# A change to a kernel

A Trainium2 kernel in raw Bass. Each change is traced through the code before it is run; then its result is given, and at the end why.

## The inputs

From the reference program:

~~~python
kernel_name = 'mk_adaln_d1_jaxref_r4_51b11c'
_drawn_inputs = setup_inputs
def setup_inputs(seed: int=0):
    np.random.seed(seed)
    _w = jnp.asarray
    def _L0_attn_setup():
        import jax, jax.numpy as jnp
        import numpy as np
        EMBED_DIM = 256
        NUM_HEADS = 16
        HEAD_DIM = EMBED_DIM // NUM_HEADS
        key = jax.random.key(seed)
        k1, k2, k3, k4 = jax.random.split(key, 4)
        B, S, D = (2, 512, EMBED_DIM)
        x = jax.random.normal(k1, (B, S, D), dtype=jnp.float32)
        xpos = jax.random.randint(k2, (B, S), 0, 512, dtype=jnp.int32)
        qkv_w = jax.random.normal(k3, (3 * D, D), dtype=jnp.float32) * D ** (-0.5)
        proj_w = jax.random.normal(k4, (D, D), dtype=jnp.float32) * D ** (-0.5)
        proj_b = jnp.zeros((D,), dtype=jnp.float32)
        return {'x': x, 'xpos': xpos, 'qkv_w': qkv_w, 'proj_w': proj_w, 'proj_b': proj_b}
    _L0_attn_in = _L0_attn_setup()
    def _L0_ffn_setup():
        import jax, jax.numpy as jnp
        import numpy as np
        B, T, D, H, R, N = (16, 256, 256, 64, 64, 8)
        key = jax.random.key(seed)
        ks = jax.random.split(key, 8)
        s = lambda k, shape, fan: jax.random.normal(k, shape, jnp.float32) / np.sqrt(fan)
        return {'x': jax.random.normal(ks[0], (B, T, D), jnp.float32), 'W_base': s(ks[1], (D, D), D), 'b_base': jnp.zeros((D,), jnp.float32), 'W_enc': s(ks[2], (N, D, H), D), 'b_enc': jnp.zeros((N, H), jnp.float32), 'W_dec': s(ks[3], (N, H, D), H), 'b_dec': jnp.zeros((N, D), jnp.float32), 'W_down': s(ks[4], (N, D, R), D), 'b_down': jnp.zeros((N, R), jnp.float32), 'W_up': s(ks[5], (N, R, D), R), 'b_up': jnp.zeros((N, D), jnp.float32), 'connected_idx': jnp.arange(N, dtype=jnp.int32)}
    _L0_ffn_in = _L0_ffn_setup()
    _L0_c = _w((lambda *s: np.random.randn(*s).astype(np.float32) * 0.05)(4, 256))
    _L0_wmod = _w((lambda *s: np.random.randn(*s).astype(np.float32) * 0.05)(256, 6 * 256) * 256 ** (-0.5))
    _d = {'L0_attn_x': _L0_attn_in['x'], 'L0_attn_xpos': _L0_attn_in['xpos'], 'L0_attn_qkv_w': _L0_attn_in['qkv_w'], 'L0_attn_proj_w': _L0_attn_in['proj_w'], 'L0_attn_proj_b': _L0_attn_in['proj_b'], 'L0_ffn_W_base': _L0_ffn_in['W_base'], 'L0_ffn_b_base': _L0_ffn_in['b_base'], 'L0_ffn_W_enc': _L0_ffn_in['W_enc'], 'L0_ffn_b_enc': _L0_ffn_in['b_enc'], 'L0_ffn_W_dec': _L0_ffn_in['W_dec'], 'L0_ffn_b_dec': _L0_ffn_in['b_dec'], 'L0_ffn_W_down': _L0_ffn_in['W_down'], 'L0_ffn_b_down': _L0_ffn_in['b_down'], 'L0_ffn_W_up': _L0_ffn_in['W_up'], 'L0_ffn_b_up': _L0_ffn_in['b_up'], 'L0_ffn_connected_idx': _L0_ffn_in['connected_idx'], 'L0_c': _L0_c, 'L0_wmod': _L0_wmod}
    _x0 = _d['L0_attn_x']
    _d['L0_attn_x'] = jax.random.normal(jax.random.fold_in(jax.random.key(seed), 1), (4, 1024, 256), dtype=_x0.dtype)
    del _x0
    return _d
def setup_inputs(seed=0):
    import zlib
    import numpy as np
    out = dict(_drawn_inputs(seed))
    spreads = {'L0_attn_proj_b': (0.0, 0.565),
     'L0_ffn_b_base': (0.0, 0.316),
     'L0_ffn_b_enc': (0.0, 0.1),
     'L0_ffn_b_dec': (0.0, 0.1),
     'L0_ffn_b_down': (0.0, 0.472),
     'L0_ffn_b_up': (0.0, 0.343)}
    factors = {'L0_attn_qkv_w': 2.818, 'L0_attn_proj_w': 2.766}
    for name, (base, spread) in spreads.items():
        noise = np.random.default_rng([zlib.crc32(name.encode()), seed]).standard_normal(out[name].shape)
        drawn = base * np.exp(spread * noise) if base else spread * noise
        out[name] = jnp.asarray(drawn.astype(out[name].dtype))
    for name, factor in factors.items():
        out[name] = (out[name] * factor).astype(out[name].dtype)
    return out
~~~

## The kernel

This version passes the check below. Parts that the changes do not touch are left out, as marked.

~~~python
from collections import Counter, deque
from contextlib import ExitStack
import concourse.bass as bass
from concourse import mybir
F = mybir.dt.float32
R = mybir.dt.float32r
I32 = mybir.dt.int32
U32 = mybir.dt.uint32
ACT = mybir.ActivationFunctionType
ALU = mybir.AluOpType
AX = mybir.AxisListType
NB, T, D = 4, 1024, 256
NH, HD = 16, 16
NE, H = 8, 64
QC = 48
QM = QC + 2
UB = 64
NU = UB * NB
NM = 32 * 8 * NB
EPS = 1e-5
PIECES = {"qk": 2, "v": 2, "proj": 2, "enc": 2, "half": 2, "base": 2, "mid": 2,
          "out": 2}
BANKED = {"modmm", "modT", "modT2", "ln1turn", "qk", "v", "mturn", "oturn", "atturn", "proj", "xturn", "enc", "gsq",
          "half", "base", "select", "mid", "out", "setupa", "setupb", "setupq", "setupc"}
SHORT = {"ln1turn", "mturn", "oturn", "atturn", "xturn", "select", "modT2"}
QUIET = {"oput", "oget", "orec", "osum", "onorm", "wbload", "gates", "ln1load", "ln1s", "ln1n", "prep", "prepb", "xload", "addx", "bn2", "ln2s", "ln2n", "xsq", "xhi", "xsp", "ehi", "elo", "wsplit", "wload", "sbc", "scale", "pick", "fetch"}
BURST = 3
SHARE = (1.2, 1.8, 1.8, 2.4)
LIGHT = 66
LEAD = 48
MB, EB, XB = (0, 1, 2), (3, 4, 5), 6
SEQ = [(gi, c) for gi in range(4 * NB - 3) for c in range(2)]
SEQ += [(4 * NB - 3 + g, c) for c in range(2) for g in range(3)]
LAST = NB - 1
PARTED = (LAST - 1, LAST)
def plan():
    due = {}
    def at(u, *steps):
        due.setdefault(u, []).extend(steps)
# ... lines 40 to 44 left out
    for b in range(NB + 1):
        B = UB * b
# ... lines 47 to 78 left out
def sums(b, th):
    return [("gsq", b, i, th) for i in range(2)] + [("half", b, p, th) for p in range(4)]
def former(b, th):
    return (b, 0) if th else (b - 1, 1)
def before(s):
    if s == ("modT2",):
        return [(("gates", 8), 1)]
    kind, b, a = s[0], s[1], s[2:]
# ... lines 87 to 153 left out
    if kind in ("gsq", "half"):
# ... lines 155 to 171 left out
def units(s, us):
    b, cc, half = s[1:]
    return us / (3.2 if b == LAST and half else 2.8 if b == 0 and not (cc and half) else 4.2)
def parts(b, cc, half):
    hqs = [SEQ.index((4 * b + 2 * cc + i, half)) for i in range(2)]
    return [hq for hq in hqs if hq < NU // 8 - 1]
def copies(gi):
    return [("copy", gi, w, i) for w in (1, 0) for i in range(6)]
def order():
# ... lines 181 to 206 left out
    def come(u):
        for s in due.get(u, ()):
            queue = waiting["short" if s[0] in SHORT else "quiet" if s[0] in QUIET else "long"]
            queue.insert(sum(w[0] == "qk" for w in queue) if s[0] == "qk" else len(queue), s)
    def next_of(queue, u, two=False):
        if queue == "long" and begun:
            return begun.pop()
        for s in waiting[queue]:
            if two and (PIECES.get(s[0], 1) > 2 or s[0] in ("qk", "gsq")):
                continue
            if all(done.get(p, u + 1) + lag <= u for p, lag in before(s)):
                waiting[queue].remove(s)
                return (s, 0) if s[0] in PIECES else s
        return None
    def ready(u):
        return len(begun) + sum(all(done.get(p, u + 1) + lag <= u for p, lag in before(s)) for s in waiting["long"])
    def put(s, u):
        out.append(s)
        step, p = s if isinstance(s[0], tuple) else (s, 0)
        if p + 1 < PIECES.get(step[0], 1):
            if step[0] in QUIET:
                put((step, p + 1), u)
            else:
                begun.append((step, p + 1))
            return
        done[step] = u
        if step[0] == "qk" and step[3] == 1:
            moving.extend(copies(4 * step[1] + step[2]))
    def maximum():
        nonlocal m
        if m < NM:
            out.append(("M", m))
            m += 1
            if m % 32 == 0:
                out.append(("mmax", m // 32 - 1))
                done[("mmax", m // 32 - 1)] = out[-3][1] if out[-3][0] == "E" else at / 4
                waiting["short"].insert(0, ("mturn", m // 32 - 1))
# ... lines 244 to 264 left out
    def alone_long(u, credit):
        for _ in range(credit):
            s = next_of("long", u)
            if s:
                put(s, u)
# ... lines 270 to 286 left out
    def weigh(w, u):
        out.append(("PV", w))
        done[("PV", w)] = u
        if w % 8 == 7 and w < NU - 1:
            hq = w // 8
            b, g = divmod(SEQ[hq][0], 4)
            part = (b, g // 2, SEQ[hq][1])
            last = hq == parts(*part)[-1]
            waiting["quiet"][:0] = [("oput", hq)] + [(k, *part) for k in ("oget", "orec", "osum", "onorm") if last]
# ... lines 296 to 315 left out
        held = any(s[0] in ("orec", "osum", "onorm") and (s[2:] == (1, 1) or ("oget", *s[1:]) in done)
                   for s in waiting["quiet"])
# ... lines 318 to 354 left out
    while begun:
        put(begun.pop(), NU)
    q = LAST
    def now(*steps):
        for s in steps:
            if s not in done:
                out.extend([(s, p) for p in range(PIECES[s[0]])] if s[0] in PIECES else [s])
    def fill(s, *pieces):
        out.extend((s, p) for p in pieces)
# ... lines 364 to 375 left out
    now(("xturn", q, 2), ("xturn", q, 3), ("xhi", q, 2), ("xhi", q, 3))
    now(("gsq", q, 0, 0), ("gsq", q, 1, 0))
    fill(base[0], 0)
    now(("xsq", q, 1), ("xsp", q, 2), ("xsp", q, 3))
    now(("enc", q, 4), ("ehi", q, 4), ("enc", q, 5), ("ehi", q, 5), ("elo", q, 4), ("enc", q, 6), ("ehi", q, 6),
        ("elo", q, 5), ("enc", q, 7), ("ehi", q, 7), ("elo", q, 6), ("elo", q, 7))
    fill(base[0], 1)
    for i in range(2):
        for p in range(3):
            fill(first[1][p], i)
    now(("gsq", q, 0, 1), ("gsq", q, 1, 1), first[1][3], ("pick", q))
    fill(base[1], 0)
    now(("select", q), ("fetch", q))
    fill(base[1], 1)
    for k in (2, 3):
        fill(base[k], 0, 1)
    now(("mid", q, 0), ("mid", q, 1), *(("out", q, k) for k in range(4)))
    return out
class Steps:
    def __init__(self):
        self.list, self.nth, self.turn = order(), {}, {}
        kinds, uses, at = Counter(), Counter(), {}
        begun, unfinished, burst = False, set(), -1
        for n, s in enumerate(self.list):
            s, piece = s if isinstance(s[0], tuple) else (s, 0)
            if s in self.turn and s[0] in PIECES:
                at[self.turn[s][0]] = n
            if s[0] in PIECES and piece == PIECES[s[0]] - 1:
                unfinished.discard(s)
            if s[0] == "projc":
                s = ("proj", *s[1:])
            if s in self.nth:
                continue
            kinds[s[0]] += 1
            self.nth[s] = kinds[s[0]]
            begun = begun or s[0] == "M"
            if s[0] == "E" and kinds["M"] == NM:
                bank = min(range(5), key=lambda x: at.get(x, -1))
            elif s[0] == "E":
                bank = min(EB, key=lambda x: at.get(x, -1))
                burst = n
            elif s[0] == "M":
                bank = s[1] % 5 if s[1] < LEAD else min(MB, key=lambda x: at.get(x, -1))
                burst = n
            elif s[0] in BANKED:
                late = kinds["PV"] == NU
                taken = {self.turn[x][0] for x in unfinished}
                free = range(7)
                if begun and not late:
                    free = ((5, 6) if not kinds["E"] or kinds["M"] == NM else
                            (XB,) if s[0] not in SHORT and at.get(XB, -1) < burst else
                            MB + EB if unfinished or at.get(XB, -1) > burst else MB + EB + (XB,))
                bank = min((i for i in free if i not in taken), key=lambda x: at.get(x, -1))
                if s[0] in PIECES:
                    unfinished.add(s)
            else:
                continue
            at[bank] = n
            self.turn[s] = (bank, uses[bank])
            uses[bank] += 1
class Link:
    def __init__(self, sem):
        self.sem, self.n = sem, 0
    def up(self):
        self.n += 1
        return self.sem, 1
    def now(self):
        return self.sem, self.n
class Waits:
    def __init__(self, e):
        self.e, self.seen = e, {}
    def wait_ge(self, sem, n):
        if n > self.seen.get(id(sem), 0):
            self.seen[id(sem)] = n
            self.e.wait_ge(sem, n)
def adaln_block(nc, x, wqkvT, wpT, pb, wbase, bbase, wenc, benc, bencc, wdec, wdecT, bdecT,
                wdown, bdown, wup, bup, cidx, cT, wmod, consts, out):
    ctx = ExitStack()
    with ctx:
        def sb(name, shape, dt=F):
            return ctx.enter_context(nc.sbuf_tensor(name, shape, dt))
        def sem(name):
            return ctx.enter_context(nc.semaphore(name))
        pM = ctx.enter_context(nc.psum_tensor("pM", [128, 3, 512], F))
        pE = ctx.enter_context(nc.psum_tensor("pE", [128, 3, 512], F))
        pO = ctx.enter_context(nc.psum_tensor("pO", [128, 512], F))
        pX = ctx.enter_context(nc.psum_tensor("pX", [128, 512], F))
        modd = nc.dram_tensor("modd", [NB, 6 * D], F, kind="Internal").ap()
        outs = nc.dram_tensor("outs", [2, 2, 128, 512], F, kind="Internal").ap()
        wsum = nc.dram_tensor("wsum", [8, 512], F, kind="Internal").ap()
        QO = sb("QO", [128, 3, 2, T], R)
        KO = sb("KO", [128, 3, 2, T], R)
        V = sb("V", [128, 2, 8, NH, HD + 1])
        P = sb("P", [128, 3, 4, 512])
# ... lines 470 to 472 left out
        AT = sb("AT", [128, 2, T])
        asum = sb("asum", [128, 512])
        orow = sb("orow", [128, 32])
        xin = sb("xin", [128, 2, D])
        h1T = sb("h1T", [128, 2, T])
        h2f = sb("h2f", [128, 2, 512])
        h2h = sb("h2h", [128, 2, T], R)
# ... lines 480 to 502 left out
        modT = sb("modT", [128, 4, NB])
# ... lines 504 to 548 left out
        be = asum[:, 0:32].rearrange("p (a b) -> p a b", a=4)
        bbr = mT[:, :, :].rearrange("p a b -> p (a b)")
        Alast = xin[:, :, :].rearrange("p a b -> p (a b)").rearrange("p (t n) -> p t n", t=4)
        modr = AT[0:NB, :, :].rearrange("p a b -> p (a b)")
        c8 = junk[:, 32:32 + 2 * NB]
        pf = P[0:2, 0, :, :].rearrange("p b n -> p (b n)")
        wenc_s, wbg = h2f, junkx[:, :].rearrange("p (c n) -> p c n", c=2)
        x_tiles = x.rearrange("b (t p) d -> b p t d", p=128)
        out_tiles = out.rearrange("b (t p) d -> b p t d", p=128)
        wmod_c = wmod.rearrange("(c p) n -> p c n", p=128)
        S = Steps()
        nth, turn = S.nth, S.turn
        s_full = [sem(f"full{i}") for i in range(7)]
        s_free = [sem(f"free{i}") for i in range(7)]
        s_pv = sem("pv")
        s_sgexp, s_hi, s_osb, s_xsq = (sem(n) for n in ("sgexp", "hi", "osb", "xsq"))
        s_sg, s_modT, s_gates, s_zero = (sem(n) for n in ("sg", "modT", "gates", "zero"))
        s_mv1, s_xn0, s_mxc, s_mv2, s_XL = (sem(n) for n in ("mv1", "xn0", "mxc", "mv2", "XL"))
        s_be, s_bT, s_nbe, s_pl, s_pick, s_idx, s_vlink = (
            sem(n) for n in ("be", "bT", "nbe", "pl", "pick", "idx", "vlink"))
        s_rsum, s_at = sem("rsum"), sem("at")
        s_Hf, s_Hh, s_Hl, s_HL, s_Xh, s_Xl = (sem(n) for n in ("Hf", "Hh", "Hl", "HLd", "Xh", "Xl"))
        s_fill, s_rs1, s_xn, s_mhl, s_rs2, s_X = (sem(n) for n in ("fill", "rs1", "xn", "mhl", "rs2", "X"))
        s_modT2, s_sbc, s_wd = (sem(n) for n in ("modT2", "sbc", "wd"))
        s_hh, s_hl, s_hL, s_wen, s_wdn, s_wdL = (
            sem(n) for n in ("hh", "hl", "hL", "wen", "wdn", "wdL"))
        s_wpg, s_wbg, s_x2, s_xone, s_wug, s_plink = (sem(n) for n in ("wpg", "wbg", "x2", "xone", "wug", "plink"))
        d_cst, d_cT, d_wmod0, d_wmod1, d_wqkv, d_kone, d_modd = (
            sem("d_" + n) for n in ("cst", "cT", "wmod0", "wmod1", "wqkv", "kone", "modd"))
        d_xin0 = [sem(f"d_xin{k}") for k in range(4)]
        d_xin, d_bc, d_sel, d_wd, d_wdn, d_wb, d_wp, d_outs = (
            sem("d_" + n) for n in ("xin", "bc", "sel", "wd", "wdn", "wb", "wp", "outs"))
        d_at, d_orow, d_sums, d_asum = (sem("d_" + n) for n in ("at", "orow", "sums", "asum"))
        d_x2 = [sem(f"d_x2{k}") for k in range(4)]
        d_out = [sem(f"d_out{k}") for k in range(4)]
        d_w = [sem(f"d_w{i}") for i in range(11)]
        d_op = [sem(f"d_op{g}") for g in range(4)]
        d_op0 = [[sem(f"d_opp{w}{half}") for half in range(2)] for w in range(2)]
        d_m = [[sem(f"d_m{i}{j}") for j in range(4)] for i in range(2)]
        def bank(s):
            i = turn[s][0]
            return pM[:, i, :] if i < 3 else pE[:, i - 3, :] if i < 6 else pX[:, :]
        def vacant(s):
            i, n = turn[s]
            return s_free[i], n
        def full(*s):
            i, n = turn[s]
            return s_full[i], n + 1
        def emptied(*s):
            i, n = turn[s]
            return s_free[i], n + 1
        def fills(s):
            return s_full[turn[s][0]], 1
        def empties(s):
            return s_free[turn[s][0]], 1
        def landed(gi):
            return d_op[gi % 4], 16 * 12 * (gi // 4 + (gi % 4 > 0))
        def hidden_of(b, h):
            return nbe if (b, h) == (LAST, 1) else mid
        def operand(buf, gi, j, rows, sl):
            base = 64 * (j % 2)
            return buf[base:base + rows, gi % 3, j // 2, sl]
        def maximum(i):
            hq, k = divmod(i, 32)
            jp, r = divmod(k, 16)
            if hq == 0:
                return hq, 2 * (r // 8) + 1 - r % 2, r // 2 % 4, jp
            return hq, 2 * jp + 1 - r % 2, r // 4, r // 2 % 2
        def move(gi, w, i, src, sl=slice(0, T)):
            par, r = divmod(i, 3)
            row, p0 = 64 * w + 32 * par, 64 * par + 16 * r
            dst = (KO if w else QO)[p0:p0 + 16, gi % 3, :, sl]
            return dst.bitcast(F), src[r][row:row + 32, sl].bitcast(F)
        def rows(hq, j):
            gi, c = SEQ[hq]
            p0, row = 64 * (j % 2) + QC, 8 * (2 * (j % 2) + j // 2)
            dst = QO[p0:p0 + 2, gi % 3, j // 2, 512 * c:512 * c + 512]
            return dst.rearrange("p (a b) -> p a b", a=4).bitcast(F), mT[row:row + 8, hq % 2, :]
        def thirds(gi, w):
            hi_, lo_ = halves(gi)
            return (hi_, lo_, hi_) if w else (hi_, hi_, lo_)
        def tokens(b, k):
            return xin[:, :, :] if b else x2[:, 2 * k:2 * k + 2, :]
        def halves(gi):
            if gi == 1:
                return h2h[:, 0, :], h2h[:, 1, :]
            return hi, lo
        def split(b, k, c):
            return (s_hL, k - 1) if b == LAST and k > 1 else (s_hl, 4 * b + 2 * (k // 2) + c + 1)
        def hidden(b, t):
            return (s_HL, t - 3) if b == LAST and t > 3 else (s_Hl, nth["ehi", b, t])
        def thrice(mm, o, xh, xl, wh, wl, start, stop):
            mm(o, xh, wh, start, False)
            mm(o, xh, wl, False, False)
            return mm(o, xl, wh, False, stop)
        def alone(b, th):
            return (b, th) == (LAST, 0)
        def begun(s):
            return s[1] == LAST and s[2] > 1
        def step(s):
            return s if isinstance(s[0], tuple) else (s, 0)
        def tensor(e):
            pe = Waits(e)
            def mm(o, lhsT, rhs, start=True, stop=True):
                return e.matmul(o, lhsT, rhs, start=start, stop=stop)
            for s in S.list:
                s, piece = step(s)
                kind = s[0]
                if s in turn and piece == 0 and not (kind == "proj" and begun(s)):
                    pe.wait_ge(*vacant(s))
                    o = bank(s)
                elif s in turn:
                    o = bank(s)
                if kind == "E":
                    u, j = s[1:]
                    hq, kb = divmod(u, 8)
                    gi, c = SEQ[hq]
                    if gi:
                        pe.wait_ge(*landed(gi))
                    else:
                        pe.wait_ge(d_op0[0][c], 16 * 6)
                        pe.wait_ge(d_op0[1][0], 16 * 6)
                        pe.wait_ge(d_op0[1][1], 16 * 6)
                    pe.wait_ge(d_m[hq % 2][j], 16 * (hq // 2 + 1))
                    mm(o, operand(KO, gi, j, QM, slice(128 * kb, 128 * kb + 128)),
                       operand(QO, gi, j, QM, slice(512 * c, 512 * c + 512))).then_inc(*fills(s))
                elif kind == "M":
                    hq, j, qb, kh = maximum(s[1])
                    gi, c = SEQ[hq]
                    q0 = 512 * c + 128 * qb
                    pe.wait_ge(d_kone, 96)
                    if gi:
# ... lines 681 to 707 left out
                elif kind == "modmm":
# ... lines 709 to 714 left out
                    a.then_inc(*fills(s))
                elif kind == "modT":
                    pe.wait_ge(s_sg, 1)
                    pe.wait_ge(d_wmod0, 16)
# ... lines 719 to 723 left out
                elif kind == "modT2":
                    pe.wait_ge(s_gates, 1)
                    for k in range(4):
                        a = e.transpose(o[:, NB * k:NB * k + NB], modr[:, 768 + 128 * k:768 + 128 * k + 128],
                                        ident[0:NB, 0:NB])
                    a.then_inc(*fills(s))
                elif kind == "ln1turn":
                    b, k = s[1:]
                    pe.wait_ge(s_xn if b else s_xn0, nth["ln1n", b, k] - (4 if b else 0))
                    pe.wait_ge(d_cst, 16)
                    for c in range(2):
                        for t in range(2):
                            a = e.transpose(o[:, 256 * c + 128 * t:256 * c + 128 * t + 128],
                                            tokens(b, k)[:, t, 128 * c:128 * c + 128], ident)
                    a.then_inc(*fills(s))
                elif kind == "qk":
                    b, g, half = s[1:]
                    r0 = 128 * g
                    c = piece
                    if c == 0:
                        pe.wait_ge(d_wqkv, 16)
                        pe.wait_ge(*emptied("ln1turn", b, 2 * half))
                        pe.wait_ge(*emptied("ln1turn", b, 2 * half + 1))
                    a = mm(o, wqkv_s[:, c, r0:r0 + 128], h1T[:, c, 512 * half:512 * half + 512], c == 0, c == 1)
                    if c == 1:
                        a.then_inc(*fills(s))
                elif kind == "v":
                    b, k = s[1:]
                    if piece == 0:
                        pe.wait_ge(d_wqkv, 16)
                        pe.wait_ge(*emptied("ln1turn", b, k))
                    t = piece
                    for c in range(2):
                        tt = 2 * k + t
                        a = mm(o[:, 256 * t:256 * t + 256], h1T[:, c, 128 * tt:128 * tt + 128],
                               wqkv_s[:, c, 512:768], c == 0, c == 1)
                    if t == 1:
                        a.then_inc(*fills(s))
                elif kind == "atturn":
                    pe.wait_ge(*emptied("oturn", NU // 8 - 1))
                    for t in range(4):
                        a = e.transpose(o[:, 128 * t:128 * t + 128], Alast[:, t, :], ident)
                    a.then_inc(*fills(s))
                elif kind == "projc":
                    b, k = s[1:]
                    p = ("proj", b, k)
                    pe.wait_ge(*vacant(p))
                    pe.wait_ge(s_at, nth["onorm", b, 0, k // 2])
                    pe.wait_ge(s_wpg, b + 1)
                    for t in range(2):
# ... lines 774 to 776 left out
                elif kind == "proj":
                    b, k = s[1:]
                    t = piece
                    for i in range(2):
                        pe.wait_ge(s_at, nth["onorm", b, i, k // 2])
# ... lines 782 to 797 left out
                elif kind == "enc":
                    b, t = s[1:]
                    c = piece
                    if c == 0:
                        pe.wait_ge(s_wen, 2)
# ... lines 803 to 808 left out
                elif kind == "half":
                    b, p, th = s[1:]
                    if piece == 0:
                        pe.wait_ge(s_xone, 1)
                        for k in (2 * th, 2 * th + 1):
# ... lines 814 to 839 left out
                elif kind == "select":
                    b = s[1]
                    L = o[0:1, 0:8]
# ... lines 843 to 910 left out
        def scalar(e):
# ... lines 912 to 914 left out
            for s in S.list:
                s, piece = step(s)
                kind = s[0]
                last = piece == PIECES.get(kind, 1) - 1
                if kind == "E":
                    u, j = s[1:]
# ... lines 921 to 927 left out
                    act.wait_ge(*full(*s))
                    e.activation(P[:, u % 3, j, :], bank(s), ACT.Exp).then_inc(*empties(s))
                elif kind == "PV" and s[1] % 8 == 7:
                    hq = s[1] // 8
# ... lines 932 to 935 left out
                elif kind == "mturn":
                    hq = s[1]
                    if hq >= 2:
                        for j in range(4):
                            act.wait_ge(d_m[hq % 2][j], 16 * (hq // 2))
                    act.wait_ge(*full(*s))
                    e.activation(mT[0:32, hq % 2, :], bank(s)[0:32, 0:128], ACT.Copy).then_inc(*empties(s))
                    if hq == 0:
                        act.wait_ge(*emptied(*s))
                        for j in (2, 3):
                            e.dma_start(*rows(hq, j)).then_inc(d_m[0][j], 16)
                elif kind == "open":
                    act.wait_ge(d_cT, 16)
                    e.activation(sg[:, 0, :], c8, ACT.Exp, scale=-1.0).then_inc(s_sgexp, 1)
                    e.dma_start(bec[:, :], bencc).then_inc(d_w[2], 16)
                    e.dma_start(bdT[:, :, :], bdecT.rearrange("(c p) n -> p c n", p=128)).then_inc(d_w[3], 16)
                elif kind == "modmm":
                    j = s[1]
                    act.wait_ge(*full(*s))
                    e.activation(modr[:, 512 * j:512 * j + 512], bank(s)[0:NB, :], ACT.Copy).then_inc(*empties(s))
                elif kind == "ln1turn":
                    b, k = s[1:]
                    if b:
                        act.wait_ge(*full("qk", b - 1, 3, 1))
                    act.wait_ge(s_modT, 1)
                    act.wait_ge(*emptied("modT"))
                    act.wait_ge(*full(*s))
                    for c in range(2):
                        a = e.activation(h1T[:, c, 256 * k:256 * k + 256], bank(s)[:, 256 * c:256 * c + 256],
                                         ACT.Identity, bias=modT[:, c, b:b + 1], scale=modT[:, 2 + c, b:b + 1])
                    a.then_inc(*empties(s))
                elif kind == "qk" and last:
                    b, g, half = s[1:]
                    gi = 4 * b + g
                    if gi == 2:
                        act.wait_ge(d_op0[0][half], 16 * 6)
                        act.wait_ge(d_op0[1][half], 16 * 6)
                    elif gi > 2:
                        act.wait_ge(*landed(gi - 1))
                    cs = slice(512 * half, 512 * half + 512)
                    act.wait_ge(d_cst, 16)
                    act.wait_ge(*full(*s))
                    e.activation(halves(gi)[0][:, cs], bank(s), ACT.Identity, scale=qscale).then_inc(s_hi, 1)
                elif kind == "v" and last:
                    b, k = s[1:]
                    if b >= 2:
# ... lines 982 to 984 left out
                    e.activation(V[:, b % 2, 2 * k:2 * k + 2, :, 0:HD],
                                 bank(s).rearrange("p (t h e) -> p t h e", t=2, e=HD),
                                 ACT.Copy).then_inc(*empties(s))
                elif kind == "atturn":
                    act.wait_ge(*full("proj", LAST - 1, 3))
                    act.wait_ge(*full(*s))
                    e.activation(AT[64:128, 1, 512:1024], bank(s)[64:128, :], ACT.Copy).then_inc(*empties(s))
                elif kind == "xturn":
                    b, k = s[1:]
# ... lines 994 to 1003 left out
                    e.activation(h2f[:, c, :], bank(s), ACT.Identity, bias=modT2[:, c, b:b + 1],
                                 scale=modT2[:, 2 + c, b:b + 1],
                                 accum_out=xbar[:, c, th:th + 1]).then_inc(*empties(s))
                elif kind == "xhi" and s[1] < LAST:
                    b, k = s[1:]
# ... lines 1009 to 1012 left out
                elif kind == "xsp" and not alone(s[1], s[2] // 2):
                    b, k = s[1:]
                    b_, th_ = former(b, k // 2)
                    if b_ >= 0:
                        for x in sums(b_, th_):
# ... lines 1018 to 1040 left out
                elif kind == "mid" and last:
# ... lines 1042 to 1048 left out
                    act.wait_ge(*full(*s))
                    e.activation(hidden_of(b, h)[0:H, :], bank(s)[0:H, :], ACT.Relu, bias=bdn[:, 0:1]).then_inc(*empties(s))
        def vector(e):
            dve = Waits(e)
            link = Link(s_vlink)
            def experts():
                dve.wait_ge(d_w[10], 16)
                e.tensor_copy(connf[:, :], conni[:, :]).then_inc(*link.up())
                dve.wait_ge(*link.now())
                e.tensor_scalar(sel[:, 4, :], connf[:, :], 0.0, 8.0, ALU.is_lt, ALU.mult).then_inc(*link.up())
                dve.wait_ge(*link.now())
                e.tensor_tensor(connf[:, :], connf[:, :], sel[:, 4, :], ALU.add).then_inc(*link.up())
                dve.wait_ge(*link.now())
                e.tensor_scalar(connf[:, :], connf[:, :], 0.0, 7.0, ALU.max, ALU.min).then_inc(*link.up())
                dve.wait_ge(*link.now())
            def squares(b):
                if b:
                    dve.wait_ge(*full("select", b - 1))
                dve.wait_ge(s_xsq, 4 * b + 4)
                e.tensor_reduce(xsq1[:, :], xsq[:, :], AX.X, ALU.add).then_inc(s_pick, 1)
            e.memset(mid[H:H + 1, :], 1.0).then_inc(s_zero, 1)
            e.memset(pO[:, :], 0.0).then_inc(s_zero, 1)
            for s in S.list:
# ... lines 1072 to 1074 left out
                if kind == "M":
# ... lines 1076 to 1080 left out
                    e.tensor_reduce(mx[:, hq % 2, k:k + 1, kh], bank(s), AX.X, ALU.max,
                                    negate=True).then_inc(*empties(s))
                elif kind == "mmax":
                    hq = s[1]
# ... lines 1085 to 1093 left out
                elif kind == "oturn":
# ... lines 1095 to 1097 left out
                    dst = Alast[:, :, 64:128].rearrange("p k (j e) -> p k j e", j=4)
                    dve.wait_ge(*full("ln1turn", LAST, 3))
                    dve.wait_ge(*link.now())
                    e.tensor_tensor(dst, v[:, :, :, 0:HD],
                                    rec[:, :, :].unsqueeze(3).to_broadcast([128, 4, 4, HD]),
                                    ALU.mult).then_inc(*empties(s))
                elif kind == "open":
                    dve.wait_ge(s_sgexp, 1)
                    e.tensor_scalar(sg[:, 1, :], sg[:, 0, :], 1.0, None, ALU.add).then_inc(*link.up())
                    dve.wait_ge(*link.now())
                    e.reciprocal(sg[:, 2, :], sg[:, 1, :]).then_inc(*link.up())
                    dve.wait_ge(*link.now())
                    dve.wait_ge(d_cT, 16)
                    e.tensor_tensor(sg[:, 0, :], sg[:, 2, :], c8, ALU.mult).then_inc(s_sg, 1)
                elif kind == "modT":
                    dve.wait_ge(*full(*s))
                    v = modT[:, :, :].rearrange("p a b -> p (a b)")
                    e.tensor_copy(v[:, 0:8], bank(s)[:, 0:8]).then_inc(s_modT, 1)
                    e.tensor_scalar(v[:, 8:16], bank(s)[:, 8:16], 1.0, None, ALU.add).then_inc(*empties(s))
                elif kind == "be":
                    e.memset(be[:, :, :], 0.0).then_inc(*link.up())
# ... lines 1119 to 1128 left out
                    if b:
                        dve.wait_ge(s_rs1, nth[s] - 4)
                        if b > 1:
                            dve.wait_ge(s_xn, nth[s] - 8)
                    for t in range(2):
                        e.bn_stats(st1[:, k, t, :], xt[:, t, :]).then_inc(*link.up())
                    dve.wait_ge(*link.now())
                    for t in range(2):
                        a = e.bn_aggr(mv1[:, k, t, :], st1[:, k, t, :])
                    a.then_inc(s_mv1, 1)
                elif kind == "ln1n" and s[1] == 0:
                    k = s[2]
                    xt = tokens(0, k)
                    dve.wait_ge(s_rs1, nth["ln1s", 0, k])
                    for t in range(2):
                        a = e.tensor_scalar(xt[:, t, :], xt[:, t, :], mv1[:, k, t, 0:1], rs1[:, k, 1, t:t + 1],
                                            ALU.subtract, ALU.mult)
                    a.then_inc(s_xn0, 1)
                elif kind == "qk" and last:
                    b, g, half = s[1:]
                    hi_, lo_ = halves(4 * b + g)
                    cs = slice(512 * half, 512 * half + 512)
                    dve.wait_ge(s_hi, nth[s])
                    e.scalar_tensor_tensor(out=lo_[:, cs], in0=bank(s), scalar=qscale,
                                           in1=hi_[:, cs].bitcast(F), op0=ALU.mult,
                                           op1=ALU.subtract).then_inc(*empties(s))
                elif kind == "proj" and last:
                    b, k = s[1:]
                    sl = x2[:, 2 * k:2 * k + 2, :]
                    dve.wait_ge(s_x2, 4 * b + k + 1)
                    dve.wait_ge(*full(*s))
                    e.tensor_tensor(sl, bank(s).rearrange("p (t n) -> p t n", t=2), sl,
                                    ALU.add).then_inc(*empties(s))
                elif kind == "bn2":
                    b, k = s[1:]
                    dve.wait_ge(*emptied("proj", b, k))
                    for t in (2 * k, 2 * k + 1):
# ... lines 1166 to 1172 left out
                elif kind == "ln2n" and s[1] == LAST:
                    b, k = s[1:]
                    dve.wait_ge(s_rs2, nth["ln2s", b, k])
                    b_, th_ = former(b, k // 2)
                    for i in range(2):
                        dve.wait_ge(*full("xturn", b_, 2 * th_ + i))
# ... lines 1179 to 1183 left out
                elif kind == "modT2":
# ... lines 1185 to 1187 left out
                    e.tensor_copy(modT2[:, :, :].rearrange("p a b -> p (a b)"),
                                  bank(s)[:, 0:16]).then_inc(*empties(s))
                    dve.wait_ge(*emptied(*s))
                    e.engine_nop().then_inc(s_modT2, 1)
                elif kind == "sbc":
# ... lines 1193 to 1198 left out
                    for p in (2 * i, 2 * i + 1):
                        e.tensor_tensor_reduce(junk[:, 0:D], wd[:, p, 0:D], bc[:, 1, :], 1.0, 0.0, ALU.mult, ALU.add,
                                               sbc[:, p:p + 1]).then_inc(*link.up())
                        dve.wait_ge(*link.now())
                elif kind == "scale":
# ... lines 1204 to 1208 left out
                    e.scalar_tensor_tensor(out=wd[:, :, D], in0=sbc[:, :], scalar=-2.0, in1=wdc[:, :], op0=ALU.mult,
                                           op1=ALU.add).then_inc(s_sbc, 1)
                elif kind == "enc" and last:
                    b, t = s[1:]
# ... lines 1213 to 1219 left out
                    dve.wait_ge(*full(*s))
                    e.tensor_tensor(h2f[:, t % 2, :], bank(s), nbe[:, :], ALU.max).then_inc(*empties(s))
                    dve.wait_ge(*emptied(*s))
                    e.engine_nop().then_inc(s_Hf, 1)
# ... lines 1224 to 1226 left out
                elif kind == "half" and last:
# ... lines 1228 to 1231 left out
                    e.tensor_tensor_reduce(junk[:, :], bank(s)[:, 0:D + 2], wd[:, p, :], 1.0, 0.0, ALU.mult, ALU.add,
                                           acc[:, th, 0, p:p + 1]).then_inc(*empties(s))
                    dve.wait_ge(*emptied(*s))
                elif kind == "gsq":
                    b, i, th = s[1:]
                    if (b, i, th) == (LAST, 0, 1):
                        squares(b)
                        e.tensor_reduce(ps[:, :], acc[:, 0, :, :].rearrange("p s x -> p x s"), AX.X,
                                        ALU.add).then_inc(*link.up())
                        dve.wait_ge(*link.now())
                        e.tensor_tensor(pl8a[:, :, :], ps[:, :].unsqueeze(2).to_broadcast([128, 4, 2]),
# ... lines 1243 to 1246 left out
                    for p in (2 * i, 2 * i + 1):
                        for r in range(2):
                            dve.wait_ge(*link.now())
                            n = 256 * (p % 2) + 128 * r
                            a = e.tensor_tensor_reduce(junk[:, 0:128], bank(s)[:, n:n + 128], ww[:, p, :], r + 1.0, 0.0,
                                                       ALU.mult, ALU.add, acc[:, th, 1 + r, p:p + 1])
                            a.then_inc(*(empties(s) if p % 2 and r else link.up()))
                    dve.wait_ge(*emptied(*s))
                elif kind == "xhi" and alone(s[1], s[2] // 2):
# ... lines 1256 to 1289 left out
                elif kind == "base" and last:
# ... lines 1291 to 1293 left out
                    e.tensor_tensor(sl, bank(s).rearrange("p (t n) -> p t n", t=2), sl,
                                    ALU.add).then_inc(*empties(s))
                elif kind == "pick":
                    b = s[1]
# ... lines 1298 to 1303 left out
                    part = acc[:, 1, :, :] if b == LAST else acc[:, :, :, :].rearrange("p h s x -> p (h s) x")
                    e.tensor_reduce(ps[:, :], part.rearrange("p s x -> p x s"), AX.X, ALU.add).then_inc(*link.up())
                    dve.wait_ge(*link.now())
                    e.tensor_tensor(pl8[:, :, :], ps[:, :].unsqueeze(2).to_broadcast([128, 4, 2]),
# ... lines 1308 to 1324 left out
                elif kind == "select":
# ... lines 1326 to 1330 left out
                    e.tensor_scalar(sel[:, 0, :], bank(s)[0:1, 0:8], -1.0 / (T * D), None,
                                    ALU.mult).then_inc(*empties(s))
                    dve.wait_ge(*emptied(*s))
                    e.max(sel[:, 1, :], sel[:, 0, :]).then_inc(*link.up())
# ... lines 1335 to 1345 left out
                elif kind == "out" and last:
# ... lines 1347 to 1351 left out
                    e.tensor_tensor(sl, bank(s).rearrange("p (t n) -> p t n", t=2), sl,
                                    ALU.add).then_inc(*empties(s))
                elif kind == "setupa":
                    dve.wait_ge(*full(*s))
                    dve.wait_ge(d_w[3], 16)
                    e.tensor_tensor(bT[:, :, :], bank(s)[:, 0:16].rearrange("p (c n) -> p c n", c=2), bdT[:, :, :],
                                    ALU.add).then_inc(*empties(s))
                    dve.wait_ge(*emptied(*s))
                    e.engine_nop().then_inc(s_bT, 1)
                    e.tensor_scalar(bTm[:, :, :], bT[:, :, :], -2.0, None, ALU.mult).then_inc(s_bT, 1)
                    e.tensor_tensor(bTq[:, :, :], bT[:, :, :], bT[:, :, :], ALU.mult).then_inc(s_bT, 1)
                elif kind == "setupb":
                    dve.wait_ge(*full(*s))
                    for p in range(4):
                        a = e.scalar_tensor_tensor(out=pl8[:, p, :], in0=bank(s)[:, 10 * p:10 * p + 2], scalar=2.0,
                                                   in1=bmask, op0=ALU.mult, op1=ALU.mult)
                    a.then_inc(*empties(s))
                    dve.wait_ge(*emptied(*s))
                    e.tensor_reduce(wdc[:, :], pl8[:, :, :], AX.X, ALU.add)
                    e.memset(wd[:, :, D + 1], 0.0).then_inc(*link.up())
                elif kind == "setupq":
                    dve.wait_ge(*full(*s))
                    e.tensor_scalar(trow[:, :], bank(s)[0:1, 0:8], float(T), None, ALU.mult).then_inc(*empties(s))
                elif kind == "setupc":
                    dve.wait_ge(*full(*s))
                    for k in range(2):
                        a = e.tensor_scalar(ww[:, :, 64 * k:64 * k + 64],
                                            bank(s).rearrange("p (a b) -> p a b", a=4)[:, :, 64 * k:64 * k + 64],
                                            bmask[:, k:k + 1], None, ALU.mult)
                    a.then_inc(*empties(s))
        def gpsimd(e):
            pool = Waits(e)
# ... lines 1384 to 1390 left out
            for s in S.list:
                s, piece = step(s)
                kind = s[0]
                if kind == "ln1s":
                    b, k = s[1:]
                    pool.wait_ge(s_mv1, nth[s])
                    e.tensor_scalar(rs1[:, k, 0, :], mv1[:, k, :, 1], EPS, None, ALU.add).then_inc(*link.up())
                    pool.wait_ge(*link.now())
                    e.tensor_tensor(rs1[:, k, 1, :], rs1[:, k, 0, :], nh[:, 0:2], ALU.pow).then_inc(s_rs1, 1)
# ... lines 1400 to 1407 left out
                elif s == ("gates", 0):
                    pool.wait_ge(*emptied("modmm", 1))
                    pool.wait_ge(*emptied("modmm", 2))
                    e.tensor_scalar(modr[:, 1024:1280], modr[:, 1024:1280], 1.0, None, ALU.add).then_inc(*link.up())
                elif kind == "gates":
                    k, i = divmod(s[1] - 1, 4)
# ... lines 1414 to 1416 left out
                    if i == 0:
                        e.tensor_scalar(sign, gate, 0.0, 2.0, ALU.is_ge, ALU.mult).then_inc(*link.up())
                        pool.wait_ge(*link.now())
                        e.tensor_scalar(sign, sign, -1.0, None, ALU.add).then_inc(*link.up())
                    elif i == 1:
                        e.tensor_tensor(size, gate, sign, ALU.mult).then_inc(*link.up())
# ... lines 1423 to 1426 left out
                elif kind == "copy" and s[1:3] == (0, 1):
                    i, half = s[3:]
                    pool.wait_ge(*emptied("qk", 0, 0, half))
                    pool.wait_ge(d_kone, 96)
                    e.dma_start(*move(0, 1, i, thirds(0, 1), slice(512 * half, 512 * half + 512))).then_inc(
# ... lines 1432 to 1504 left out
                elif kind == "ln2s":
                    b, k = s[1:]
                    t0 = 2 * k
                    pool.wait_ge(s_mv2, nth[s])
                    e.tensor_scalar(rs2[:, 0, t0:t0 + 2], mv2[:, t0:t0 + 2, 1], EPS, None, ALU.add).then_inc(*link.up())
                    pool.wait_ge(*link.now())
                    e.tensor_tensor(rs2[:, 1, t0:t0 + 2], rs2[:, 0, t0:t0 + 2], nh[:, 0:2],
# ... lines 1512 to 1533 left out
                elif kind == "fetch":
# ... lines 1535 to 1543 left out
                    pool.wait_ge(d_w[9], 16)
                    e.tensor_tensor(wug[H:H + 1, :], wug[H:H + 1, :], bbr[H:H + 1, :], ALU.add).then_inc(*link.up())
                    pool.wait_ge(*link.now())
                    e.tensor_tensor(wug[:, :], wug[:, :], bc[0:H + 1, 3, :], ALU.mult).then_inc(s_wug, 1)
        def sync(e):
# ... lines 1549 to 1561 left out
            for s in S.list:
# ... lines 1563 to 1572 left out
                elif kind == "copy" and s[1] == 0 and s[2] == 0:
                    i, half = s[3:]
                    sp.wait_ge(*emptied("qk", 0, 0, half))
                    sp.wait_ge(d_kone, 96)
                    e.dma_start(*move(0, 0, i, thirds(0, 0), slice(512 * half, 512 * half + 512))).then_inc(
                        d_op0[0][half], 16)
                elif kind == "copy" and s[1]:
                    gi, w, i = s[1:]
                    sp.wait_ge(*emptied("qk", gi // 4, gi % 4, 0))
                    sp.wait_ge(*emptied("qk", gi // 4, gi % 4, 1))
                    sp.wait_ge(d_kone, 96)
                    if divided:
# ... lines 1585 to 1639 left out
                elif kind == "ln1load":
                    b, k = s[1:]
                    sp.wait_ge(*(full("ln1turn", b, k - 1) if k else full("ln1turn", b - 1, 3)))
                    e.dma_start(xin[:, :, :], x_tiles[b, :, 2 * k:2 * k + 2, :]).then_inc(d_xin, 16)
                elif kind == "prep":
# ... lines 1645 to 1659 left out
                elif kind == "xload":
# ... lines 1661 to 1663 left out
                    else:
                        sp.wait_ge(*full("ln1turn", 0, k))
                    e.dma_start(x2[:, 2 * k:2 * k + 2, :], x_tiles[b, :, 2 * k:2 * k + 2, :]).then_inc(d_x2[k], 16)
                elif kind == "fetch":
# ... lines 1668 to 1690 left out
def kernel(**inputs):
# ... lines 1692 to 1706 left out
    qk = wqkvT[:, :2 * D].reshape(D, 2, 4, 2, 2, HD).transpose(0, 2, 1, 4, 5, 3).reshape(D, 2 * D)
# ... lines 1708 to 1718 left out
    args = [nc.dram_tensor(n, a.shape, mybir.dt.from_np(a.dtype), kind="ExternalInput").ap()
            for n, a in arrays.items()]
    out = nc.dram_tensor("out_0", (NB, T, D), F, kind="ExternalOutput").ap()
# ... lines 1722 to 1725 left out
~~~

## The check

Each version is built for the chip and then run in the instruction-level simulator with its race detector on. The run must end, and the outputs must be finite and agree with the reference within bounds. A version can fail by a data race, a semaphore race, a deadlock, NaN or inf, wrong values, a read of memory that it has not written, or a refusal by the build. The simulator fills memory that was never written with NaN and refuses most reads of bytes that still belong to an earlier tile.

## Change 1, to the kernel above

~~~diff
--- before.py
+++ after.py
@@ -953,7 +953,7 @@
                     j = s[1]
                     act.wait_ge(*full(*s))
                     e.activation(modr[:, 512 * j:512 * j + 512], bank(s)[0:NB, :], ACT.Copy).then_inc(*empties(s))
-                elif kind == "ln1turn":
+                elif kind == "ln1turn" and s[1] < 2:
                     b, k = s[1:]
                     if b:
                         act.wait_ge(*full("qk", b - 1, 3, 1))
@@ -1144,6 +1144,15 @@
                         a = e.tensor_scalar(xt[:, t, :], xt[:, t, :], mv1[:, k, t, 0:1], rs1[:, k, 1, t:t + 1],
                                             ALU.subtract, ALU.mult)
                     a.then_inc(s_xn0, 1)
+                elif kind == "ln1turn" and s[1] > 1:
+                    b, k = s[1:]
+                    dve.wait_ge(*full("qk", b - 1, 3, 1))
+                    dve.wait_ge(*emptied("modT"))
+                    dve.wait_ge(*full(*s))
+                    for c in range(2):
+                        a = e.tensor_scalar(h1T[:, c, 256 * k:256 * k + 256], bank(s)[:, 256 * c:256 * c + 256],
+                                            modT[:, 2 + c, b:b + 1], modT[:, c, b:b + 1], ALU.mult, ALU.add)
+                    a.then_inc(*empties(s))
                 elif kind == "qk" and last:
                     b, g, half = s[1:]
                     hi_, lo_ = halves(4 * b + g)
~~~

### Trace

1. Hunks in order.
   - Scalar: the `ln1turn` branch now takes only `s[1] < 2`, so batches 2 and 3 (k = 0..3, eight steps) leave ScalarE. Their three kinds of wait, two activations each and one `empties(s)` go with them.
   - Vector: a new branch takes `s[1] > 1`. It waits on `full("qk", b-1, 3, 1)`, `emptied("modT")` and `full(*s)`, then issues two `tensor_scalar` ops from the PSUM bank to `h1T[:, c, 256k:256k+256]`, the second with `empties(s)`. `s_modT` is not waited on.

2. Coverage. b = 0, 1 match `< 2` on ScalarE and b = 2, 3 match `> 1` on VectorE. No turn has two evacuators or none, so `s_free[i]` still rises once per turn. The part of the vector chain before this branch that is printed tests other kinds. Example: ("ln1turn", 2, 0) with turn (i, n) has PE wait `s_free[i] >= n`, fill to n+1, and VectorE raise free to n+1.

3. Can increments of one `s_free[i]` from two engines race? The next holder of bank i is filled only after `pe.wait_ge(*vacant(s))`, and its evacuator waits `full(*s)`. The increments are therefore chained through PE, whichever engine makes them. The same chain rules out a bank conflict: PE has completed its four transposes before `full`, and does not write again before `empties`.

4. Values. The activation gave scale·x + bias, with scale `modT[:, 2 + c, b:b + 1]` and bias `modT[:, c, b:b + 1]`. The new op multiplies by the first pointer and adds the second. For c = 1, k = 3 the source is columns 256:512 and the destination 768:1024, both [128, 256]. At most the rounding differs, since the Trainium skill's ScalarE page describes a single-rounding affine.

5. Legality. There is one PSUM tensor input, an fp32 SBUF output and two fp32 [128, 1] pointers of one dtype. The VectorE page allows this form, and the PSUM limit of one tensor input is kept. The instruction does not have two SBUF tensor inputs.

6. Is `modT` complete for VectorE without `s_modT`? Columns 0:8 (shift, entries 0 and 1) come from `tensor_copy(v[:, 0:8], ...)` with `s_modT`. Columns 8:16 come from the next `tensor_scalar`, with `empties(s)`. Both are on VectorE, and the new branch waits for the later one's completion. The VectorE page says DRAIN alone is not visibility, but a semaphore or one intervening op removes the stale read. Here the later producer's completion semaphore is waited on. ScalarE's use of both semaphores in batches 0 and 1 is unchanged.

7. Overwriting `h1T`. For b = 2 the old contents are read by PE in qk and v of batch 1. `full("qk", 1, 3, 1)` covers the final qk half. A v step preceding ("ln1turn", 2, k) in the list is covered by `full(*s)`, since matmuls complete in program order. Same-list position makes this the same guarantee ScalarE had. ScalarE's batch 1 writes were seen by PE through `emptied("ln1turn", 1, ...)` before those reads, so the write after write across engines is ordered too.

8. Readers of the new data. PE qk waits `emptied("ln1turn", b, 2 * half)` and the next one; v waits `emptied("ln1turn", b, k)`. The engine of the writer does not enter. The first tensor_scalar (c = 0) carries no increment, but VectorE's queue is strict FIFO and the second one's increment follows it.

9. Can VectorE block for ever? Each engine walks `S.list`. At ("ln1turn", 2, 0) VectorE waits for PE at that same entry and for qk (1, 3, 1), which ScalarE waited for at this very position. PE needs `s_xn`, fed by ln1n entries resting on ln1s; the printed vector ln1s work sits at its own entry. `before` is partly left out, but the position of the waits is unchanged, so a cycle would need a wait on a later VectorE entry, and none appears in the printed lines.

10. What did ScalarE lose? Later ScalarE evacuations wait `full(*s)` of their own, and `Waits.seen` is rebuilt, so no suppressed wait is left dangling. Hidden scalar lines (xsp, v guards) cannot be checked. Does anyone use an ln1turn emptying as proof of other ScalarE work? The printed uses are only qk and v, reading `h1T`. `xin` reuse goes by `full("ln1turn", ...)`, which is a PE event.

11. Forecast: the riskiest access is the cross-engine write of `h1T` at b = 2, closed by `full("qk", b - 1, 3, 1)` with `full(*s)`; the `modT` read is closed by `emptied("modT")`. No fault was found in the printed lines, so a pass is expected, with the left-out scalar guards as the remaining doubt.

Verdict before the run: it passes the check (chance of passing: 88 in 100).

### Result

The version passed the check. It also gave the right result on a Trainium2 chip.

## Why change 1 passed

A near version failed with a data race:

~~~text
PsumBankConflict: PSUM bank conflict (core 0): DVE READ(pE) and the earlier Activation READ(pE) both use PSUM bank 5, partitions 0-31, and nothing orders them: the earlier instruction is Activation instruction #415 and engine DVE is only synchronized with Activation instructions through #414.
Prior Instruction I-8139 : ACT Activation wait:S[full5]>=123 out=[dt.float32@h1T_set:[[2048, 128], [1, 256]]] in=[dt.float32@pE_set+1024:[[1536, 128], [1, 256]], dt.float32@modT_set+2:[[16, 128], [1, 1]], dt.float32@modT_set+10:[[16, 128], [1, 1]], 0] func=ActivationFunctionType.Identity  update:S[free5]++1
[cut]
~~~

From that version to this one (the hunks that bear on the fault; 6 others are left out):

~~~diff
--- before.py
+++ after.py
@@ -392,10 +392,7 @@
     now(("mid", q, 0), ("mid", q, 1), *(("out", q, k) for k in range(4)))
     return out
-def shared(s):
-    return s[0] == "ln1turn" and s[1] > 1
 class Steps:
     def __init__(self):
         self.list, self.nth, self.turn = order(), {}, {}
-        self.former, held = {}, {}
         kinds, uses, at = Counter(), Counter(), {}
         begun, unfinished, burst = False, set(), -1
@@ -970,5 +954,5 @@
                     act.wait_ge(*full(*s))
                     e.activation(modr[:, 512 * j:512 * j + 512], bank(s)[0:NB, :], ACT.Copy).then_inc(*empties(s))
-                elif kind == "ln1turn":
+                elif kind == "ln1turn" and s[1] < 2:
                     b, k = s[1:]
                     if b:
@@ -977,5 +961,5 @@
                     act.wait_ge(*emptied("modT"))
                     act.wait_ge(*full(*s))
-                    for c in range(1 if shared(s) else 2):
+                    for c in range(2):
                         a = e.activation(h1T[:, c, 256 * k:256 * k + 256], bank(s)[:, 256 * c:256 * c + 256],
                                          ACT.Identity, bias=modT[:, c, b:b + 1], scale=modT[:, 2 + c, b:b + 1])
@@ -1161,11 +1145,13 @@
                                             ALU.subtract, ALU.mult)
                     a.then_inc(s_xn0, 1)
-                elif shared(s):
+                elif kind == "ln1turn" and s[1] > 1:
                     b, k = s[1:]
                     dve.wait_ge(*full("qk", b - 1, 3, 1))
                     dve.wait_ge(*emptied("modT"))
                     dve.wait_ge(*full(*s))
-                    e.tensor_scalar(h1T[:, 1, 256 * k:256 * k + 256], bank(s)[:, 256:512], modT[:, 3, b:b + 1],
-                                    modT[:, 1, b:b + 1], ALU.mult, ALU.add).then_inc(s_h1, 1)
+                    for c in range(2):
+                        a = e.tensor_scalar(h1T[:, c, 256 * k:256 * k + 256], bank(s)[:, 256 * c:256 * c + 256],
+                                            modT[:, 2 + c, b:b + 1], modT[:, c, b:b + 1], ALU.mult, ALU.add)
+                    a.then_inc(*empties(s))
                 elif kind == "qk" and last:
                     b, g, half = s[1:]
~~~

The likeliest break is two engines reading one `ln1turn` bank together. The Trainium skill's PSUM page says two different engines on one bank and 32-partition quadrant collide, reads against reads included, even at disjoint columns.

The near version did this. ScalarE ran `for c in range(1 if shared(s) else 2)`, taking columns 0:256 for `s[1] > 1`, while VectorE took `bank(s)[:, 256:512]`. Both waited only for `full(*s)` on the bank, and nothing put one read behind the other. The printed ACT instruction I-8139 waits `S[full5]>=123` and reads `pE_set+1024`, which is 1024/512 = 2, so bank 3 + 2 = 5. Its operands `modT_set+2` and `modT_set+10` are shift and scale for b = 2, c = 0. DVE was ordered only through #414, one short of #415. The DVE instruction is not named; it is likely the `tensor_scalar` of that same turn.

Here `kind == "ln1turn" and s[1] < 2` and `kind == "ln1turn" and s[1] > 1` give each turn one evacuator. VectorE reads both halves, then raises `empties(s)`, and PE's `pe.wait_ge(*vacant(s))` holds back the next holder. The near version's `s_h1` is therefore not needed. The near version on a chip: not run.

The trace in hindsight. The decisive steps are 2 and 3: one evacuator per turn (batches 2 and 3, 2 × 4 = 8 turns on VectorE), and `vacant` before each refill. Step 7 closes the cross-engine write of `h1T`, and step 6 the `modT` read. Steps 9 and 10 rested partly on left-out lines: `before` and the scalar `xsp` and `v` guards. The simulator pass settles the deadlock doubt of step 9 and the hidden-guard doubt of step 10 for the simulator; the chip run gave the right result too.

To carry over. When a PSUM evacuation moves between ScalarE and VectorE, check that each bank turn has one reading engine, or a wait between the two; disjoint columns of one bank do not separate them.
